# A change to a kernel

A Trainium2 kernel in raw Bass. Each change is traced through the code before it is run; then its result is given, and at the end why.

## The inputs

From the reference program:

~~~python
kernel_name = 'mk_gnn_preln_d2_gnn_r8_b7bef5'
~~~

The reference program's inputs, by name, type and shape:

~~~text
x: float32 [12500, 32]
src: int32 [200000]
dst: int32 [200000]
edge_attr_16: float32 [200000, 16]
L0_gnn_w1a: float32 [48, 96]
L0_gnn_b1a: float32 [96]
L0_gnn_w1b: float32 [96, 96]
L0_gnn_b1b: float32 [96]
L0_gnn_w2a: float32 [128, 48]
L0_gnn_b2a: float32 [48]
L0_gnn_w2b: float32 [48, 32]
L0_gnn_b2b: float32 [32]
~~~

## The kernel

This version passes the check below. Parts that the changes do not touch are left out, as marked.

~~~python
from contextlib import ExitStack
import concourse.bass as bass
from concourse import mybir
FP32 = mybir.dt.float32
BF16 = mybir.dt.bfloat16
FP16 = mybir.dt.float16
FP8 = mybir.dt.float8e3
U8 = mybir.dt.uint8
I32 = mybir.dt.int32
ALU = mybir.AluOpType
ACT = mybir.ActivationFunctionType
AX = mybir.AxisListType
P = 128
N = 12500
E = 200000
DN = 32
DE = 16
DI = DN + DE
DH = 2 * DI
# ... lines 20 to 22 left out
J = -(-N // P)
NP = P * J
NL = N - P * (J - 1)
G = 16
T = 1568
EP = P * T
EL = E - (P - 1) * T
PAD_NODE = NP - 1
BITS = 7
ROUND = 12582912.0
# ... lines 33 to 38 stand in the diff
WINDOWS = NP // WD
WG = P // WD
WC = WD * J
TD = T + SLOTS * G
assert P == 1 << BITS and WD == 1 << WBITS and T == J * G and WC <= 512 and T % G == 0 and NP > N and EP >= E and J % ZB == 0 and ZW <= 512
# ... lines 44 to 49 left out
class Dram:
    def __init__(self, nc):
        dram = lambda name, shape, dt=FP32: nc.dram_tensor(name, shape, dt).ap()
# ... lines 53 to 59 stand in the diff
    def __init__(self, nc, ctx, dram, tag):
        self.tag, self.dram = tag, dram
        sb = lambda name, shape, dt=FP32: ctx.enter_context(nc.sbuf_tensor(f"{name}_{tag}", shape, dt))
        self.banks = ctx.enter_context(nc.psum_tensor(f"banks_{tag}", [P, 8, 512], FP32))
        self.x = sb("x_nodes", [P, J * DN])
        self.h = sb("h_nodes", [P, J * DN])
# ... lines 66 to 71 stand in the diff
        self.iota = sb("iota_row", [P, P])
        self.iota16 = sb("iota_row16", [P, P], BF16)
        self.ident = sb("identity", [P, P])
        self.zeros = sb("zeros", [P, 512])
        self.zeros16 = sb("zeros16", [P, P], BF16)
# ... lines 77 to 84 left out
        sb = lambda name, shape, dt=FP32: ctx.enter_context(nc.sbuf_tensor(f"{name}_{tag}", shape, dt))
        self.src = sb("src_ends", [P, T], I32)
        self.dst = sb("dst_ends", [P, T], I32)
        self.src_part = sb("src_part", [P, T])
        self.src_place = sb("src_place", [P, T])
        self.dst_part = sb("dst_part", [P, T])
        self.dst_place = sb("dst_place", [P, T])
def setup(nc, b, edges, ins):
    with ExitStack() as ctx:
        sem = lambda name: ctx.enter_context(nc.semaphore(f"{name}_{b.tag}"))
        sb = lambda name, shape, dt=FP32: ctx.enter_context(nc.sbuf_tensor(f"{name}_{b.tag}", shape, dt))
        filled, loaded, attrs_copied, iotas, ident_made, split = (
            sem("filled"), sem("loaded"), sem("attrs_copied"), sem("iotas"), sem("ident_made"), sem("split"))
# ... lines 98 to 100 left out
        block = ctx.enter_context(nc.Block())
# ... lines 102 to 127 left out
        def _(pool):
            nc.gpsimd.iota(iota_i[:, :], pattern=[[1, P]], base=0, channel_multiplier=0).then_inc(iotas, 1)
            nc.gpsimd.memset(b.ident[:, :], 0.0).then_inc(ident_made, 1)
            pool.wait_ge(ident_made, 1)
            nc.gpsimd.affine_select(out=b.ident[:, :], in_=b.ident[:, :], compare_op=ALU.not_equal, fill=1.0,
                                    base=0, pattern=[[-1, P]], channel_multiplier=1).then_inc(ident_made, 1)
            pool.wait_ge(ident_made, 2)
# ... lines 135 to 156 left out
def inverse_root(nc, dve, root, value, term, done, n):
    nc.vector.reciprocal(root, root).then_inc(done, 1)
    dve.wait_ge(done, n + 1)
    nc.vector.tensor_tensor(term, root, root, ALU.mult).then_inc(done, 1)
    dve.wait_ge(done, n + 2)
    nc.vector.tensor_tensor(term, term, value, ALU.mult).then_inc(done, 1)
    dve.wait_ge(done, n + 3)
    nc.vector.tensor_scalar(term, term, -0.5, 1.5, ALU.mult, ALU.add).then_inc(done, 1)
    dve.wait_ge(done, n + 4)
    nc.vector.tensor_tensor(root, root, term, ALU.mult).then_inc(done, 1)
    dve.wait_ge(done, n + 5)
def layer_norm_relu(nc, b, tag):
    tag = f"{tag}_{b.tag}"
    with ExitStack() as ctx:
        done = ctx.enter_context(nc.semaphore(f"ln_done_{tag}"))
        rooted = ctx.enter_context(nc.semaphore(f"ln_rooted_{tag}"))
        mean = ctx.enter_context(nc.sbuf_tensor(f"ln_mean_{tag}", [P, J], FP32))
        var = ctx.enter_context(nc.sbuf_tensor(f"ln_var_{tag}", [P, J], FP32))
        term = ctx.enter_context(nc.sbuf_tensor(f"ln_newton_{tag}", [P, J], FP32))
        square = ctx.enter_context(nc.sbuf_tensor(f"ln_square_{tag}", [P, J * DN], FP32))
        block = ctx.enter_context(nc.Block())
# ... lines 178 to 199 left out
        def _(act):
            act.wait_ge(done, 6)
            nc.scalar.sqrt(mean[:, :], var[:, :]).then_inc(rooted, 1)
def store_table(nc, b, tile):
    tag = b.tag
    with nc.semaphore(f"table_stored_{tag}") as stored, nc.Block() as block:
        @block.sync
# ... lines 207 to 266 stand in the diff
    sums_to = per_node(agg_tile[:, :], DH + 1) if messages else per_node(b.f[:, :])
    with nc.Block() as block:
        @block.gpsimd
        def _(pool):
            with pool.Fori(0, T // G) as i:
                pool.wait_ge(s["idx_ready"], i + 1)
                pool.sem_inc(s["taken"], 1)
                for c in range(G):
                    pool.indirect_dma_start(out=rows[:, c, 0:DN], out_offset=None, in_=b.dram.table,
                                            in_offset=bass.IndirectOffsetOnAxis(ap=idx[:, c:c + 1], axis=0)) \
                        .then_inc(s["gathered"], 16)
                pool.wait_ge(s["gathered"], (i + 1) * (G * 16))
                pool.sem_inc(s["rows_ready"], 1)
            pool.inc_swdge_sem([s["gathered"]], [T * 16], mode="sub")
        if messages:
            @block.sync
            def _(sp):
                attrs = b.dram.attrs.rearrange("(p t) d -> p t d", t=T)
                with sp.Fori(0, T // G) as i:
                    sp.wait_ge(s["idx_ready"], i + 1)
                    sp.sem_inc(s["taken"], 1)
                    sp.dma_start(rows[:, :, DN:DI], attrs[:, bass.ds(i * G, G), :]).then_inc(s["attrs"], 16)
                    sp.wait_ge(s["attrs"], (i + 1) * 16)
                    sp.sem_inc(s["attrs_ready"], 1)
            @block.scalar
            def _(act):
                with act.Fori(0, T // G) as i:
                    for c in range(0, G, 2):
                        act.wait_ge(s["turned"], i * (G // 2) + c // 2 + 1)
                        nc.scalar.copy(turn[:, :], work[:, 0:P]).then_inc(s["turn_read"], 1)
# ... lines 297 to 312 left out
                        nc.vector.tensor_scalar(msg[:, r, :], work[:, 256:256 + DN], 0.0, None, ALU.max).then_inc(s["mix_read"], 1)
# ... lines 314 to 330 left out
            def zero(z, **flags):
                return nc.tensor.matmul(sums[:, z, 0:ZW], b.zeros[:, 0:P], b.zeros[:, 0:ZW], skip_group_check=True, **flags)
# ... lines 333 to 335 left out
            pe.sem_inc(s["mix_read"], 1)
# ... lines 337 to 359 left out
def node_mlp(nc, b, agg_tile):
    B = 2
    with ExitStack() as ctx:
        tag = b.tag
        sem = lambda name: ctx.enter_context(nc.semaphore(f"mlp_{name}_{tag}"))
        staged, turned, turn_read, agg_mixed, agg_read, hidden, hidden_read, out_made, out_added, filled = (
            sem("staged"), sem("tiles_turned"), sem("tiles_turn_read"), sem("agg_mixed"), sem("agg_mix_read"),
            sem("hidden_made"), sem("hidden_read"), sem("out_made"), sem("out_added"), sem("mid_filled"))
        agg_in = ctx.enter_context(nc.sbuf_tensor(f"agg_in_{tag}", [P, B, DH + 1], FP32))
        h_in = ctx.enter_context(nc.sbuf_tensor(f"h_in_{tag}", [P, B, DN], FP32))
        agg_t = ctx.enter_context(nc.sbuf_tensor(f"agg_t_{tag}", [DH + 1, B * P], FP32))
        h_t = ctx.enter_context(nc.sbuf_tensor(f"h_t_{tag}", [DN, B * P], FP32))
        mix = ctx.enter_context(nc.sbuf_tensor(f"agg_mix_{tag}", [DH, B * P], FP32))
        mid = ctx.enter_context(nc.sbuf_tensor(f"mid_{tag}", [P, B * P], FP32))
        block = ctx.enter_context(nc.Block())
# ... lines 375 to 398 left out
        def _(act):
            act.wait_ge(filled, 2)
            with act.Fori(0, J // B) as i:
                act.wait_ge(agg_mixed, i + 1)
                nc.scalar.copy(mix[:, :], ps[0:DH, 1, 0:B * P]).then_inc(agg_read, 1)
                act.wait_ge(hidden, i + 1)
                nc.scalar.activation(mid[0:DI, :], ps[0:DI, 2, 0:B * P], ACT.Relu, bias=b.b2a[:, :]).then_inc(hidden_read, 1)
# ... lines 406 to 432 left out
        sb = lambda name, shape, dt=FP32: ctx.enter_context(nc.sbuf_tensor(f"any_{name}", shape, dt))
        tiles = (sb("idx", [P, G], I32), sb("rows", [P, G, 64]), sb("turn", [P, P]), sb("msg", [P, 2, DN]),
                 sb("part_hot", [P, 2, P]), sb("spread", [P, 2, J * DN]), sb("w_third", [P, DN]))
# ... lines 436 to 448 left out
            def _(dve):
                nc.vector.tensor_copy(b.f[:, :], b.h[:, :]).then_inc(s["scaled"], 1)
                dve.wait_ge(s["scaled"], 1)
# ... lines 452 to 455 left out
                def _(dve):
                    nc.vector.tensor_tensor(per_node(spread[:, 0, :]), per_node(b.f[:, :]), spread_over(b.src_norm[:, :]),
                                            ALU.mult).then_inc(s["scaled"], 1)
                @block.sync
                def _(sp):
                    sp.wait_ge(s["scaled"], 1)
                    sp.dma_start(b.dram.table.rearrange("(p j) d -> p (j d)", j=J), spread[:, 0, :]).then_inc(s["stored"], 16)
                    sp.wait_ge(s["stored"], 16)
# ... lines 464 to 468 left out
                def _(dve):
                    combine(nc, dve, b, s["scaled"])
            start_again()
def combine(nc, dve, b, scaled):
# ... lines 473 to 476 left out
    nc.vector.scalar_tensor_tensor(out=b.f[:, :], in0=b.h[:, :], scalar=ALPHA, in1=b.f[:, :], op0=ALU.mult,
                                   op1=ALU.add).then_inc(scaled, 1)
    dve.wait_ge(scaled, 3)
def store_result(nc, b, out):
    with nc.semaphore(f"result_added_{b.tag}") as added, nc.semaphore(f"result_stored_{b.tag}") as stored, nc.Block() as block:
        @block.vector
        def _(dve):
            nc.vector.tensor_tensor(b.f[:, :], b.f[:, :], b.x[:, :], ALU.add).then_inc(added, 1)
        @block.sync
        def _(sp):
            sp.wait_ge(added, 1)
            sp.dma_start(out[0:P * (J - 1), :].rearrange("(j p) d -> p j d", p=P), per_node(b.f[:, :])[:, 0:J - 1, :]).then_inc(stored, 16)
# ... lines 489 to 501 stand in the diff
        inner = sb("dst_in_window", [P, T], I32)
        window_f, inner_f = sb("dst_window_f", [P, T]), sb("dst_in_window_f", [P, T])
        next_i, next_f = sb("next_first_int", [P, 1], I32), sb("next_first", [P, 1])
# ... lines 505 to 511 stand in the diff
        def _(pool):
            nc.gpsimd.memset(ones[:, :], 1.0).then_inc(tri, 1)
            nc.gpsimd.memset(below[:, :], 1.0).then_inc(tri, 1)
# ... lines 515 to 520 stand in the diff
            sp.dma_start(next_i[0:P - 2, :], ins["dst"][T:T * (P - 1)].rearrange("(p t) -> p t", t=T)[:, 0:1],
                         allow_slow_non_contiguous=True).then_inc(first_in, 16)
            sp.dma_start(next_i[P - 2:P - 1, :], ins["dst"][T * (P - 1):T * (P - 1) + 1].rearrange("(p t) -> p t", t=1)) \
                .then_inc(first_in, 16)
# ... lines 525 to 533 stand in the diff
            n = [0]
            def step(ins_):
                n[0] += 1
                ins_.then_inc(made, 1)
                dve.wait_ge(made, n[0])
# ... lines 539 to 566 left out
            nc.vector.tensor_copy(column[:, :], start[:, :]).then_inc(counted, 1)
            step(nc.vector.tensor_tensor(last[:, :], start[:, :], b.in_deg[:, :], ALU.add))
            step(nc.vector.tensor_scalar(last[:, :], last[:, :], -1.0, 0.0, ALU.add, ALU.max))
            step(nc.vector.tensor_scalar(part[:, :], last[:, :], 1.0 / T, 0.5 / T - 0.5, ALU.mult, ALU.add))
            step(nc.vector.tensor_scalar(part[:, :], part[:, :], ROUND, None, ALU.add))
            step(nc.vector.tensor_scalar(part[:, :], part[:, :], ROUND, None, ALU.subtract))
# ... lines 573 to 590 stand in the diff
        sem = lambda name: ctx.enter_context(nc.semaphore(f"{name}_{b.tag}"))
        sb = lambda name, shape, dt=FP32: ctx.enter_context(nc.sbuf_tensor(f"{name}_{b.tag}", shape, dt))
        gathered = [sem(f"gathered{s}") for s in range(SLOTS)]
        attrs_in = [sem(f"attrs_in{s}") for s in range(SLOTS)]
        keys_in = [sem(f"keys_in{s}") for s in range(SLOTS)]
        sums_out = [sem(f"sums_out{s}") for s in range(SLOTS)]
        counts_out = [sem(f"counts_out{s}") for s in range(SLOTS)]
# ... lines 598 to 628 stand in the diff
                    pool.sem_inc(taken, 1)
                    for c in range(G):
                        pool.indirect_dma_start(out=rows[:, s, c, 0:DN], out_offset=None, in_=b.dram.table,
                                                in_offset=bass.IndirectOffsetOnAxis(ap=idx[:, s, c:c + 1], axis=0)) \
# ... lines 633 to 643 stand in the diff
                sp.dma_start(b.dram.counts[bass.ds(at, 1)].rearrange("a p j c -> (a p) (j c)"),
                             stage[:, s, :, :].rearrange("p j c -> p (j c)")).then_inc(counts_out[s], 16)
            with sp.Fori(0, n_loops) as i:
                for s in range(SLOTS):
                    g = i * SLOTS + s
                    sp.wait_ge(turned, (g + 1) * Q)
                    sp.sem_inc(passed, 1)
                    sp.dma_start(rows[:, s, :, DN:DI], attrs[:, bass.ds(g * G, G), :]).then_inc(attrs_in[s], 16)
                    sp.wait_ge(summed, g * G + G + 1)
                    sp.sem_inc(passed, 1)
# ... lines 654 to 667 stand in the diff
                store(s, J + s)
            for s in range(SLOTS):
                sp.wait_ge(sums_out[s], (n_loops + 1) * 16)
                sp.wait_ge(counts_out[s], (n_loops + 1) * 16)
        @block.vector
        def _(dve):
            nc.vector.memset(rows[:, :, :, DN:64], 0.0).then_inc(filled, 1)
# ... lines 675 to 715 stand in the diff
            with act.Fori(0, n_loops) as i:
                for s in range(SLOTS):
# ... lines 718 to 724 stand in the diff
                        nc.scalar.activation(to, of, ACT.Copy, scale=0.5, saturate=True).then_inc(count_read, 1)
# ... lines 726 to 781 stand in the diff
        sem = lambda name: ctx.enter_context(nc.semaphore(f"{name}_{b.tag}"))
        sb = lambda name, shape, dt=FP32: ctx.enter_context(nc.sbuf_tensor(f"{name}_{b.tag}", shape, dt))
        fetched = [sem(f"fetched{s}") for s in range(SLOTS)]
        pointed, copied, has_made, spread_made, carried, added, passed = (
            sem("pointed"), sem("copied"), sem("has_made"), sem("carry_spread"), sem("carried"), sem("carry_added"),
            sem("fetch_passed"))
# ... lines 788 to 790 left out
        block = ctx.enter_context(nc.Block())
# ... lines 792 to 794 left out
        def _(pool):
            with pool.Fori(0, J // (C * SLOTS)) as i:
                for s in range(SLOTS):
# ... lines 798 to 803 left out
                    for c in range(C):
                        pool.indirect_dma_start(out=got[:, s, c, :], out_offset=None, in_=rows_of,
                                                in_offset=bass.IndirectOffsetOnAxis(ap=idx[:, s, c:c + 1], axis=0)) \
# ... lines 807 to 836 left out
        def _(pe):
            for third in range(DH // DN):
                pe.wait_ge(spread_made, third + 1)
                if third:
                    pe.wait_ge(added, third * ZB)
                for z in range(ZB):
                    last = nc.tensor.matmul(b.banks[:, z, 0:ZW], end_hot[:, :], spread[:, z * ZW:(z + 1) * ZW],
                                            start=True, stop=True)
                last.then_inc(carried, 1)
SPLITS = 3
WF = SPLITS * DN + 1
TILES = 4
HEAD = J % TILES
BLOCKS = J // TILES
KC = 14
CHUNKS = J // KC
assert HEAD == 2 and BLOCKS % 2 == 0 and J % KC == 0
def propagate(nc, b, exact):
    with ExitStack() as ctx:
        sem = lambda name: ctx.enter_context(nc.semaphore(f"{name}_{b.tag}"))
        sb = lambda name, shape, dt=FP32: ctx.enter_context(nc.sbuf_tensor(f"{name}_{b.tag}", shape, dt))
        chunk_in = [sem(f"chunk_in{k}") for k in range(CHUNKS)]
        head_in, prepared, started, swept, drained, folded, fresh, passed, chain, stacked = (
            sem("head_in"), sem("prop_prepared"), sem("prop_started"), sem("chunk_used"), sem("block_drained"),
            sem("block_folded"), sem("parts_fresh"), sem("sweep_passed"), sem("fresh_chain"), sem("stack_made"))
# ... lines 862 to 870 left out
        block = ctx.enter_context(nc.Block())
        SWEEP, FOLD = (0, 1), (2, 3)
# ... lines 873 to 940 left out
                def step(ins_):
                    steps[0] += 1
                    ins_.then_inc(chain, 1)
                    dve.wait_ge(chain, n * CHAIN + steps[0])
# ... lines 945 to 1021 left out
def needs_general(nc, b, exact, unsorted, flag):
    with nc.semaphore("flag_made") as made, nc.semaphore("flag_turned") as turned, \
            nc.sbuf_tensor("bad_rows", [P, 2], FP32) as bad, nc.Block() as block:
        @block.vector
        def _(dve):
# ... lines 1027 to 1033 left out
            dve.wait_ge(made, 4)
            nc.vector.tensor_copy(flag[:, :], bad[0:1, 1:2]).then_inc(made, 1)
            dve.wait_ge(made, 5)
        @block.tensor
        def _(pe):
            pe.wait_ge(made, 3)
            nc.tensor.matmul(b.banks[0:1, 0, 0:P], bad[:, 0:1], b.ident[:, :], start=True, stop=True).then_inc(turned, 1)
def general_way(nc, ins, out, dram):
    with ExitStack() as ctx:
        b = Kept(nc, ctx, dram, "any")
# ... lines 1044 to 1050 stand in the diff
    with ExitStack() as ctx:
        b = Kept(nc, ctx, dram, "fast")
        exact = ctx.enter_context(nc.sbuf_tensor("counts_exact", [P, J], FP32))
        unsorted = ctx.enter_context(nc.sbuf_tensor("unsorted", [P, 1], FP32))
        with ExitStack() as edge_ctx:
# ... lines 1056 to 1067 stand in the diff
        layer_norm_relu(nc, b, "mid")
        propagate(nc, b, exact)
        needs_general(nc, b, exact, unsorted, flag)
        store_result(nc, b, out)
def program(nc, ins, out):
    dram = Dram(nc)
    with nc.sbuf_tensor("general_flag", [1, 1], I32) as flag:
# ... lines 1075 to 1081 left out
def kernel(**inputs):
# ... lines 1083 to 1086 left out
    arrays, ins = {}, {}
    for name in INPUTS:
        a = np.ascontiguousarray(inputs[name])
        arrays[f"in_{name}"] = a
        ins[name] = nc.dram_tensor(f"in_{name}", a.shape, mybir.dt.from_np(a.dtype), kind="ExternalInput").ap()
# ... lines 1092 to 1095 left out
~~~

## The check

Each version is built for the chip and then run in the instruction-level simulator with its race detector on. The run must end, and the outputs must be finite and agree with the reference within bounds. A version can fail by a data race, a semaphore race, a deadlock, NaN or inf, wrong values, a read of memory that it has not written, or a refusal by the build. The simulator fills memory that was never written with NaN and refuses most reads of bytes that still belong to an earlier tile.

## Change 1, to the kernel above

~~~diff
--- before.py
+++ after.py
@@ -33,6 +33,7 @@
 ZB = 7
 ZJ = J // ZB
 ZW = ZJ * DN
+PLACES_HERE = 6
 SLOTS = 2
 WD = 4
 WBITS = 2
@@ -53,7 +54,6 @@
         self.table = dram("row_table", (NP, DN))
         self.attrs = dram("attrs_padded", (EP, DE))
         self.keys = dram("edge_keys", (EP, 2))
-        self.starts = dram("window_starts", (1, WINDOWS), I32)
         self.running = dram("running_sums", (P, TD, DH))
         self.counts = dram("edge_counts", (J + SLOTS, P, J, P), U8)
 class Kept:
@@ -66,6 +66,7 @@
         self.f = sb("f_nodes", [P, J * DN])
         self.in_deg = sb("in_deg", [P, J])
         self.in_cap = sb("in_cap", [P, J])
+        self.out_cap = sb("out_cap", [P, J])
         self.in_inv = sb("in_inv", [P, J])
         self.src_norm = sb("src_norm", [P, J])
         self.dst_norm = sb("dst_norm", [P, J])
@@ -207,60 +208,79 @@
         def _(sp):
             sp.dma_start(b.dram.table.rearrange("(p j) d -> p (j d)", j=J), tile[:, :]).then_inc(stored, 16)
             sp.wait_ge(stored, 16)
-def degrees(nc, b, edges):
+def degrees(nc, b, edges, sides):
     with ExitStack() as ctx:
         sem = lambda name: ctx.enter_context(nc.semaphore(f"{name}_{b.tag}"))
         sb = lambda name, shape, dt=FP32: ctx.enter_context(nc.sbuf_tensor(f"{name}_{b.tag}", shape, dt))
-        hot, used, summed, normed = sem("hot_made"), sem("hot_used"), sem("deg_summed"), sem("deg_normed")
-        rooted = sem("deg_rooted")
-        term, out_cap = sb("deg_newton", [P, J]), sb("out_cap", [P, J])
-        part_hot = sb("part_hot", [P, 2, 2, G // 2, P], BF16)
-        place_hot = sb("place_hot", [P, 2, 2, G // 2, J], BF16)
+        hot, stages, place_made, used, summed, normed, rooted = (sem("hot_made"), sem("places_staged"), sem("place_hot_made"), sem("hot_used"), sem("deg_summed"),
+                                                         sem("deg_normed"), sem("deg_rooted"))
+        term = sb("deg_newton", [P, J])
+        part_hot = sb("part_hot", [P, 2, sides, G // 2, P], BF16)
+        place_hot = sb("place_hot", [P, 2, sides, G // 2, J], BF16)
+        staged = sb("places_staged", [P, 2, sides, G // 2])
         count = b.banks
         block = ctx.enter_context(nc.Block())
         H = G // 2
+        ends = ((edges.dst_part, edges.dst_place), (edges.src_part, edges.src_place))[0:sides]
+        norms = ((b.in_cap, b.dst_norm), (b.out_cap, b.src_norm))[0:sides]
+        @block.gpsimd
+        def _(pool):
+            with pool.Fori(0, T // G) as i:
+                for s in range(2):
+                    pool.wait_ge(used, i * 2 + s + 1)
+                    for k, (_, place) in enumerate(ends):
+                        nc.gpsimd.tensor_copy(staged[:, s, k, :], place[:, bass.ds((i * 2 + s) * H, H)]).then_inc(stages, 1)
+                        pool.wait_ge(stages, (i * 2 + s) * (2 * sides) + (2 * k + 1))
+                        pool.sem_inc(stages, 1)
+                        for c in range(PLACES_HERE, H):
+                            nc.gpsimd.tensor_scalar(place_hot[:, s, k, c, :], b.iota16[:, 0:J], staged[:, s, k, c:c + 1],
+                                                    None, ALU.is_equal).then_inc(place_made, 1)
         @block.vector
         def _(dve):
             with dve.Fori(0, T // G) as i:
                 for s in range(2):
                     dve.wait_ge(used, i * 2 + s + 1)
-                    for k, (part, place) in enumerate(((edges.dst_part, edges.dst_place), (edges.src_part, edges.src_place))):
+                    for k, (part, place) in enumerate(ends):
                         for c in range(H):
                             col = bass.ds((i * 2 + s) * H + c, 1)
                             nc.vector.tensor_scalar(part_hot[:, s, k, c, :], b.iota16[:, :], part[:, col], None,
                                                     ALU.is_equal).then_inc(hot, 1)
-                            nc.vector.tensor_scalar(place_hot[:, s, k, c, :], b.iota16[:, 0:J], place[:, col], None,
-                                                    ALU.is_equal).then_inc(hot, 1)
+                            if c < PLACES_HERE:
+                                nc.vector.tensor_scalar(place_hot[:, s, k, c, :], b.iota16[:, 0:J], place[:, col], None,
+                                                        ALU.is_equal).then_inc(hot, 1)
             dve.wait_ge(summed, 1)
             nc.vector.tensor_copy(b.in_deg[:, :], count[:, 0, 0:J]).then_inc(normed, 1)
-            nc.vector.tensor_scalar(b.in_cap[:, :], count[:, 0, 0:J], 1.0, None, ALU.max).then_inc(normed, 1)
-            nc.vector.tensor_scalar(out_cap[:, :], count[:, 1, 0:J], 1.0, None, ALU.max).then_inc(normed, 1)
-            dve.wait_ge(normed, 3)
+            for k, (cap, _) in enumerate(norms):
+                nc.vector.tensor_scalar(cap[:, :], count[:, k, 0:J], 1.0, None, ALU.max).then_inc(normed, 1)
+            dve.wait_ge(normed, 1 + sides)
             nc.vector.reciprocal(b.in_inv[:, :], b.in_cap[:, :]).then_inc(normed, 1)
-            dve.wait_ge(rooted, 2)
-            inverse_root(nc, dve, b.src_norm[:, :], out_cap[:, :], term[:, :], normed, 4)
-            inverse_root(nc, dve, b.dst_norm[:, :], b.in_cap[:, :], term[:, :], normed, 9)
+            dve.wait_ge(rooted, sides)
+            for k, (cap, norm) in enumerate(norms):
+                inverse_root(nc, dve, norm[:, :], cap[:, :], term[:, :], normed, 2 + sides + 5 * k)
         @block.scalar
         def _(act):
-            act.wait_ge(normed, 3)
-            nc.scalar.sqrt(b.src_norm[:, :], out_cap[:, :]).then_inc(rooted, 1)
-            nc.scalar.sqrt(b.dst_norm[:, :], b.in_cap[:, :]).then_inc(rooted, 1)
+            act.wait_ge(normed, 1 + sides)
+            for cap, norm in norms:
+                nc.scalar.sqrt(norm[:, :], cap[:, :]).then_inc(rooted, 1)
         @block.tensor
         def _(pe):
             zero = lambda k, **flags: nc.tensor.matmul(count[:, k, 0:J], b.zeros16[:, 0:P], b.zeros16[:, 0:J],
                                                        skip_group_check=True, **flags)
-            zero(0, start=True, stop=False)
-            zero(1, start=True, stop=False).then_inc(used, 2)
+            for k in range(sides):
+                last = zero(k, start=True, stop=False)
+            last.then_inc(used, 2)
             with pe.Fori(0, T // G) as i:
                 for s in range(2):
-                    pe.wait_ge(hot, (i * 2 + s + 1) * 4 * H)
-                    for k in range(2):
+                    pe.wait_ge(hot, (i * 2 + s + 1) * (sides * (H + PLACES_HERE)))
+                    pe.wait_ge(place_made, (i * 2 + s + 1) * (sides * (H - PLACES_HERE)))
+                    for k in range(sides):
                         for c in range(H):
                             last = nc.tensor.matmul(count[:, k, 0:J], part_hot[:, s, k, c, :], place_hot[:, s, k, c, :],
                                                     start=False, stop=False, skip_group_check=True)
                     last.then_inc(used, 1)
-            zero(0, start=False, stop=True)
-            zero(1, start=False, stop=True).then_inc(summed, 1)
+            for k in range(sides):
+                last = zero(k, start=False, stop=True)
+            last.then_inc(summed, 1)
 def edge_sums(nc, b, edges, agg_tile, messages, s, tiles, third=None):
     idx, rows, turn, msg, part_hot, spread, w_third = tiles
     sums, work = b.banks, b.banks[:, ZB, :]
@@ -489,13 +509,13 @@
             sp.dma_start(out[P * (J - 1):N, :], b.f[0:NL, (J - 1) * DN:J * DN]).then_inc(stored, 16)
             sp.wait_ge(stored, 32)
 def prepare_sorted(nc, b, edges, ins, kept):
-    same, cont, last_row, unsorted = kept
+    same, cont, last_row, window_row, unsorted = kept
     with ExitStack() as ctx:
         sem = lambda name: ctx.enter_context(nc.semaphore(f"{name}_{b.tag}"))
         sb = lambda name, shape, dt=FP32: ctx.enter_context(nc.sbuf_tensor(f"{name}_{b.tag}", shape, dt))
-        made, keyed, first_in, summed, counted, moved, starts_out, starts_in, tri = (
+        made, keyed, first_in, summed, counted, moved, tri = (
             sem("prep_made"), sem("keys_made"), sem("next_first_in"), sem("below_summed"), sem("prep_counted"),
-            sem("keys_stored"), sem("starts_stored"), sem("starts_turned"), sem("triangle_made"))
+            sem("keys_stored"), sem("triangle_made"))
         node = sb("dst_number", [P, T])
         keys = sb("keys", [P, T, 2])
         window = sb("dst_window", [P, T], I32)
@@ -505,7 +525,7 @@
         below, ones = sb("triangle", [P, P]), sb("ones", [P, P])
         column, through = sb("column_count", [P, J]), sb("columns_through", [P, J])
         start, last = sb("node_start", [P, J]), sb("node_last", [P, J])
-        part, turned_starts = sb("last_part", [P, J]), sb("turned_starts", [J, WG], I32)
+        part, first_of = sb("last_part", [P, J]), sb("first_of_window", [P, WG])
         drop = sb("drop_any", [P, T])
         block = ctx.enter_context(nc.Block())
         @block.gpsimd
@@ -515,6 +535,11 @@
             pool.wait_ge(tri, 2)
             nc.gpsimd.affine_select(out=below[:, :], in_=below[:, :], compare_op=ALU.is_gt, fill=0.0, base=0,
                                     pattern=[[1, P]], channel_multiplier=-1).then_inc(tri, 1)
+            nc.gpsimd.memset(first_of[:, :], 0.0).then_inc(tri, 1)
+            nc.gpsimd.memset(window_row[:, :], 0).then_inc(tri, 1)
+            pool.wait_ge(tri, 5)
+            nc.gpsimd.affine_select(out=first_of[:, :], in_=first_of[:, :], compare_op=ALU.not_equal, fill=2.0, base=0,
+                                    pattern=[[-WD, WG]], channel_multiplier=1).then_inc(tri, 1)
         @block.sync
         def _(sp):
             sp.wait_ge(made, 1)
@@ -525,9 +550,6 @@
             sp.wait_ge(keyed, 2)
             sp.dma_start(b.dram.keys.rearrange("(p t) k -> p (t k)", t=T), keys[:, :, :].rearrange("p t k -> p (t k)")) \
                 .then_inc(moved, 16)
-            sp.wait_ge(starts_in, 1)
-            sp.dma_start(b.dram.starts.rearrange("a (j w) -> (a j) w", w=WG), turned_starts[:, :]).then_inc(starts_out, 16)
-            sp.wait_ge(starts_out, 16)
             sp.wait_ge(moved, 16)
         @block.vector
         def _(dve):
@@ -573,18 +595,16 @@
             step(nc.vector.tensor_scalar(part[:, :], part[:, :], float(TD - T), float(TD - T), ALU.mult, ALU.add))
             step(nc.vector.tensor_tensor(last_row[:, :], last[:, :], part[:, :], ALU.add))
             dve.wait_ge(summed, 2)
-            step(nc.vector.tensor_copy(turned_starts[:, :].unsqueeze(2),
-                                       b.banks[0:J, 2, 0:P].rearrange("j (w d) -> j w d", d=WD)[:, :, 0:1]))
-            dve.sem_inc(starts_in, 1)
+            step(nc.vector.tensor_copy(window_row[:, 0:J], b.banks[0:WG, 2, 0:J]))
             dve.wait_ge(keyed, 2)
         @block.tensor
         def _(pe):
-            pe.wait_ge(tri, 3)
+            pe.wait_ge(tri, 6)
             nc.tensor.matmul(b.banks[:, 0, 0:J], below[:, :], b.in_deg[:, :], start=True, stop=True)
             nc.tensor.matmul(b.banks[:, 1, 0:J], ones[:, :], b.in_deg[:, :], start=True, stop=True).then_inc(summed, 1)
             pe.wait_ge(counted, 1)
-            nc.tensor.transpose(b.banks[0:J, 2, 0:P], start[:, :], b.ident[:, :]).then_inc(summed, 1)
-def messages_and_counts(nc, b, edges, same, tail):
+            nc.tensor.matmul(b.banks[0:WG, 2, 0:J], first_of[:, :], start[:, :], start=True, stop=True).then_inc(summed, 1)
+def messages_and_counts(nc, b, edges, same, window_row, tail):
     Q = 4
     QC, QW = G // Q, WG // Q
     with ExitStack() as ctx:
@@ -598,31 +618,49 @@
         indexed, taken, passed, turned, turn_read, mixed, mix_read, summed = (
             sem("indexed"), sem("rows_taken"), sem("passed"), sem("pairs_turned"), sem("pairs_read"), sem("mixed"),
             sem("mix_read"), sem("run_summed"))
-        hot, counted, count_read, local_made, filled, starts_in, tailed = (
-            sem("window_hot"), sem("window_counted"), sem("counts_read"), sem("keys_local"), sem("loop_filled"),
-            sem("starts_loaded"), sem("tail_kept"))
+        hot, hot_used, counted, count_read, local_made, filled, keys_pointed, keys_turned, tailed, rooted, all_summed = (
+            sem("window_hot"), sem("window_hot_used"), sem("window_counted"), sem("counts_read"), sem("keys_local"), sem("loop_filled"),
+            sem("keys_pointed"), sem("keys_turned"), sem("tail_kept"), sem("out_rooted"), sem("all_summed"))
         idx = sb("idx", [P, SLOTS, G], I32)
         rows = sb("rows", [P, SLOTS, G, 64])
         turn = sb("turn", [P, 2, 2 * P])
         sums = sb("run_sums", [P, SLOTS, G, DH])
-        starts = sb("starts", [1, WINDOWS], I32)
-        keys = sb("window_keys", [P, SLOTS, WG, 2])
+        key_idx = sb("key_idx", [WG, SLOTS], I32)
+        raw_keys = sb("raw_keys", [P, SLOTS, P, 2])
+        keys = sb("window_keys", [P, SLOTS, WG])
         local = sb("local_keys", [P, SLOTS, WG])
+        term = sb("out_newton", [P, J])
         base = sb("window_base", [P, 1])
         iota_i, iota_w = sb("iota_wide_int", [P, WC], I32), sb("iota_wide", [P, WC], FP16)
         part_hot = sb("window_src_hot", [P, 2, QW, P], BF16)
         place_hot = sb("window_place_hot", [P, 2, QW, WC], BF16)
         stage = sb("count_stage", [P, SLOTS, J, P], U8)
         block = ctx.enter_context(nc.Block())
-        T_BANK, M_BANK, C_BANK = (0, 1), 2, (4, 6)
+        T_BANK, S_BANK, M_BANK, C_BANK = 0, 1, 2, (4, 6)
+        KEYS_AT = 400
         n_loops = J // SLOTS
         @block.gpsimd
         def _(pool):
             nc.gpsimd.iota(iota_i[:, :], pattern=[[1, WC]], base=0, channel_multiplier=0).then_inc(filled, 1)
+            def fetch_keys(s, group):
+                nc.gpsimd.tensor_copy(key_idx[:, s:s + 1], window_row[:, group]).then_inc(keys_pointed, 1)
+                pool.wait_ge(keys_pointed, group_number + 1)
+                pool.sem_inc(taken, 1)
+                pool.indirect_dma_start(out=raw_keys[0:WG, s, :, :].rearrange("p e k -> p (e k)"), out_offset=None,
+                                        in_=b.dram.keys.rearrange("e (k a) -> (e k) a", a=1),
+                                        in_offset=bass.IndirectOffsetOnAxis(ap=key_idx[:, s:s + 1], axis=0)).then_inc(keys_in[s], 16)
+            pool.wait_ge(filled, 8)
+            group_number = 0
+            fetch_keys(0, slice(0, 1))
             with pool.Fori(0, n_loops) as i:
                 for s in range(SLOTS):
                     g = i * SLOTS + s
                     pool.wait_ge(turned, (g + 1) * Q)
+                    pool.sem_inc(taken, 1)
+                    pool.wait_ge(keys_turned, g + 1)
+                    pool.sem_inc(taken, 1)
+                    group_number = g + 1
+                    fetch_keys(1 - s, bass.ds(g + 1, 1))
                     pool.sem_inc(taken, 1)
                     nc.gpsimd.tensor_copy(idx[:, s, :], edges.src[:, bass.ds(g * G, G)]).then_inc(indexed, 1)
                     pool.wait_ge(indexed, g + 1)
@@ -633,11 +671,8 @@
                             .then_inc(gathered[s], 16)
         @block.sync
         def _(sp):
-            sp.dma_start(starts[:, :], b.dram.starts).then_inc(starts_in, 16)
-            sp.wait_ge(starts_in, 16)
             attrs = b.dram.attrs.rearrange("(p t) d -> p t d", t=T)
-            firsts = [sp.alloc_register(f"window_first{w}") for w in range(8)]
-            sp.wait_ge(filled, 6)
+            sp.wait_ge(filled, 8)
             def store(s, at):
                 sp.dma_start(b.dram.running[:, bass.ds(at * G, G) if not isinstance(at, int) else slice(at * G, (at + 1) * G), :],
                              sums[:, s, :, :]).then_inc(sums_out[s], 16)
@@ -654,14 +689,6 @@
                     sp.wait_ge(count_read, (g + 1) * (WG // 2))
                     sp.sem_inc(passed, 1)
                     store(s, g)
-                    sp.wait_ge(hot, (g + 1) * (2 * WG))
-                    sp.sem_inc(passed, 1)
-                    for w in range(0, WG, 8):
-                        for k in range(0, 8, 4):
-                            sp.reg_load(firsts[k:k + 4], starts[0:1, bass.ds(g * WG + (w + k), 4)])
-                        for k in range(8):
-                            first = sp.snap(firsts[k], min_val=0, max_val=E)
-                            sp.dma_start(keys[:, s, w + k, :], b.dram.keys[bass.ds(first, P), :]).then_inc(keys_in[s], 16)
             for s in range(SLOTS):
                 sp.wait_ge(summed, SLOTS * G + J * G - (SLOTS - 1 - s) * G)
                 sp.wait_ge(count_read, (SLOTS + J - (SLOTS - 1 - s)) * (WG // 2))
@@ -675,41 +702,51 @@
             nc.vector.memset(sums[:, :, :, :], 0.0).then_inc(filled, 1)
             nc.vector.memset(stage[:, :, :, :], 0).then_inc(filled, 1)
             nc.vector.memset(base[:, :], 0.0).then_inc(filled, 1)
-            dve.wait_ge(filled, 5)
+            nc.vector.memset(raw_keys[:, :, :, :], 0.0).then_inc(filled, 1)
+            dve.wait_ge(filled, 6)
             nc.vector.memset(rows[:, :, :, DI:DI + 1], 1.0).then_inc(filled, 1)
             nc.vector.tensor_copy(iota_w[:, :], iota_i[:, :]).then_inc(filled, 1)
-            dve.wait_ge(filled, 7)
+            dve.wait_ge(filled, 8)
             dve.sem_inc(hot, SLOTS * 2 * WG)
             dve.sem_inc(summed, SLOTS * G)
             with dve.Fori(0, n_loops) as i:
                 for s in range(SLOTS):
                     g = i * SLOTS + s
-                    dve.wait_ge(keys_in[s], (i + 1) * (WG * 16))
-                    nc.vector.tensor_scalar(local[:, s, :].unsqueeze(2), keys[:, s, :, 1:2], base[:, :], None,
+                    dve.wait_ge(keys_turned, g + 2)
+                    nc.vector.tensor_copy(keys[:, s, :], b.banks[:, M_BANK, KEYS_AT:KEYS_AT + WG]).then_inc(local_made, 1)
+                    nc.vector.tensor_scalar(local[:, s, :], b.banks[:, M_BANK, KEYS_AT + WG:KEYS_AT + 2 * WG], base[:, :], None,
                                             ALU.subtract).then_inc(local_made, 1)
-                    dve.wait_ge(local_made, g * 2 + 1)
+                    dve.wait_ge(local_made, g * 3 + 2)
                     nc.vector.tensor_scalar(base[:, :], base[:, :], float(WG * WC), None, ALU.add).then_inc(local_made, 1)
                     for q in range(Q):
-                        dve.wait_ge(counted, g * (WG // 2) + (q + 1) * (QW // 2))
+                        dve.wait_ge(hot_used, g * (WG // 2) + (q + 1) * (QW // 2))
                         for w in range(QW):
                             k = q * QW + w
-                            nc.vector.tensor_scalar(part_hot[:, q % 2, w, :], b.iota16[:, :], keys[:, s, k, 0:1], None,
+                            nc.vector.tensor_scalar(part_hot[:, q % 2, w, :], b.iota16[:, :], keys[:, s, k:k + 1], None,
                                                     ALU.is_equal).then_inc(hot, 1)
                             nc.vector.tensor_scalar(place_hot[:, q % 2, w, :], iota_w[:, :], float(k * WC), local[:, s, k:k + 1],
                                                     ALU.add, ALU.is_equal).then_inc(hot, 1)
-                        for c in range(q * QC, (q + 1) * QC):
+                            if w < QW - QC:
+                                continue
+                            c = q * QC + w - (QW - QC)
                             if c % QC == 0:
-                                dve.wait_ge(mix_read, g * Q + q + 2)
+                                dve.wait_ge(mix_read, g * Q + (q + 2))
                             before = sums[:, s, c - 1, :] if c else sums[:, 1 - s, G - 1, :]
-                            dve.wait_ge(summed, SLOTS * G + g * G + c)
+                            dve.wait_ge(summed, g * G + (SLOTS * G + c))
                             nc.vector.scalar_tensor_tensor(out=sums[:, s, c, :], in0=before, scalar=same[:, bass.ds(g * G + c, 1)],
                                                            in1=sums[:, s, c, :], op0=ALU.mult, op1=ALU.add).then_inc(summed, 1)
             dve.wait_ge(summed, SLOTS * G + T)
             nc.vector.tensor_copy(tail[:, :], sums[:, SLOTS - 1, G - 1, :]).then_inc(tailed, 1)
-            dve.wait_ge(tailed, 1)
+            dve.wait_ge(all_summed, 1)
+            nc.vector.tensor_reduce(b.src_norm[:, :], b.banks[:, S_BANK, 0:WC].rearrange("p (j d) -> p j d", d=WD), AX.X,
+                                    ALU.add).then_inc(tailed, 1)
+            dve.wait_ge(tailed, 2)
+            nc.vector.tensor_scalar(b.out_cap[:, :], b.src_norm[:, :], 1.0, None, ALU.max).then_inc(tailed, 1)
+            dve.wait_ge(rooted, 1)
+            inverse_root(nc, dve, b.src_norm[:, :], b.out_cap[:, :], term[:, :], tailed, 3)
         @block.scalar
         def _(act):
-            act.wait_ge(filled, 7)
+            act.wait_ge(filled, 8)
             act.sem_inc(turn_read, 1)
             act.sem_inc(mix_read, 1)
             act.sem_inc(count_read, SLOTS * (WG // 2))
@@ -718,7 +755,7 @@
                     g = i * SLOTS + s
                     def read_counts(r):
                         at = C_BANK[r % 2]
-                        act.wait_ge(counted, SLOTS * (QW // 2) + g * (WG // 2) + (r + 1))
+                        act.wait_ge(counted, g * (WG // 2) + (r + 1))
                         act.sem_inc(passed, 1)
                         to = stage[:, s, :, 2 * r * WD:(2 * r + 2) * WD].bitcast(FP8).rearrange("p j (w d) -> p w j d", d=WD)
                         of = b.banks[:, at:at + 2, 0:WC].rearrange("p w (j d) -> p w j d", d=WD)
@@ -726,56 +763,92 @@
                     act.wait_ge(counts_out[s], (i + 1) * 16)
                     act.wait_ge(sums_out[s], (i + 1) * 16)
                     act.sem_inc(passed, 1)
-                    for q in range(Q):
-                        m = q % 2
+                    def keep_turned(q):
                         act.wait_ge(turned, SLOTS * Q + g * Q + (q + 1))
-                        nc.scalar.copy(turn[:, m, :], b.banks[:, T_BANK[m], 0:2 * P]).then_inc(turn_read, 1)
-                        read_counts(q * (QW // 2))
-                        read_counts(q * (QW // 2) + 1)
+                        nc.scalar.copy(turn[:, q % 2, :], b.banks[:, T_BANK, 0:2 * P]).then_inc(turn_read, 1)
+                    def relu_messages(q):
                         act.wait_ge(mixed, 2 * g * Q + 2 * (q + 1))
                         nc.scalar.activation(sums[:, s, q * QC:(q + 1) * QC, :].rearrange("p (k o) d -> p o k d", o=2),
                                              b.banks[:, M_BANK:M_BANK + 2, 0:QC // 2 * DH].rearrange("p o (k d) -> p o k d", d=DH),
                                              ACT.Relu).then_inc(mix_read, 1)
-                        read_counts(q * (QW // 2) + 2)
-                        read_counts(q * (QW // 2) + 3)
+                    keep_turned(0)
+                    relu_messages(0)
+                    for r in range(WG // 2):
+                        read_counts(r)
+                        q, at = divmod(r, QW // 2)
+                        if q < Q - 1 and at == 1:
+                            keep_turned(q + 1)
+                        if q < Q - 1 and at == 2:
+                            relu_messages(q + 1)
+            act.wait_ge(tailed, 3)
+            nc.scalar.sqrt(b.src_norm[:, :], b.out_cap[:, :]).then_inc(rooted, 1)
         @block.tensor
         def _(pe):
+            pe.sem_inc(hot_used, SLOTS * (QW // 2))
+            def turn_keys(s):
+                for k in range(2):
+                    last = nc.tensor.matmul(b.banks[:, M_BANK, KEYS_AT + k * WG:KEYS_AT + (k + 1) * WG], raw_keys[:, s, :, k],
+                                            b.ident[:, 0:WG], start=True, stop=True, skip_group_check=True)
+                last.then_inc(keys_turned, 1)
+            nc.tensor.matmul(b.banks[:, S_BANK, 0:P], b.zeros16[:, :], b.zeros16[:, :], start=True, stop=False, skip_group_check=True)
+            for at in range(P, WC, P):
+                nc.tensor.matmul(b.banks[:, S_BANK, at:min(at + P, WC)], b.zeros16[:, :], b.zeros16[:, 0:min(P, WC - at)],
+                                 start=True, stop=False, skip_group_check=True)
+            pe.sem_inc(keys_turned, 1)
+            pe.wait_ge(keys_in[0], 16)
+            turn_keys(0)
             pe.sem_inc(turned, SLOTS * Q)
-            pe.sem_inc(counted, SLOTS * (QW // 2))
             with pe.Fori(0, n_loops) as i:
                 for s in range(SLOTS):
                     g = i * SLOTS + s
                     def count(r):
+                        m = (r // (QW // 2)) % 2
                         pe.wait_ge(hot, SLOTS * 2 * WG + g * (2 * WG) + 4 * (r + 1))
                         pe.wait_ge(count_read, g * (WG // 2) + (r + WG - 1))
                         for k in range(2):
                             w = (2 * r + k) % QW
-                            m = (r // (QW // 2)) % 2
                             last = nc.tensor.matmul(b.banks[:, C_BANK[r % 2] + k, 0:WC], part_hot[:, m, w, :],
                                                     place_hot[:, m, w, :], start=True, stop=True)
                         last.then_inc(counted, 1)
+                        for k in range(2):
+                            w = (2 * r + k) % QW
+                            last = nc.tensor.matmul(b.banks[:, S_BANK, 0:WC], part_hot[:, m, w, :], place_hot[:, m, w, :],
+                                                    start=False, stop=False, skip_group_check=True)
+                        last.then_inc(hot_used, 1)
                     pe.wait_ge(gathered[s], (i + 1) * (G * 16))
                     pe.wait_ge(attrs_in[s], (i + 1) * 16)
-                    for q in range(Q):
-                        m = q % 2
+                    def turn_rows(q):
                         for k in range(QC // 2):
                             c = q * QC + 2 * k
-                            last = nc.tensor.transpose(b.banks[:, T_BANK[m], k * P:(k + 1) * P],
+                            last = nc.tensor.transpose(b.banks[:, T_BANK, k * P:(k + 1) * P],
                                                        rows[:, s, c:c + 2, :].rearrange("p c d -> p (c d)"), b.ident[:, :])
                         last.then_inc(turned, 1)
-                        count(q * (QW // 2))
-                        count(q * (QW // 2) + 1)
+                    def mix(q):
                         pe.wait_ge(turn_read, g * Q + (q + 2))
                         pe.wait_ge(mix_read, g * Q + (q + 1))
+                        if q == 0:
+                            pe.wait_ge(local_made, g * 3 + 2)
+                        if q == Q - 1:
+                            pe.wait_ge(keys_in[1 - s], (i + (1 + s)) * 16)
+                            turn_keys(1 - s)
                         for k in range(QC):
                             at = 64 * (k % 2)
                             last = nc.tensor.matmul(b.banks[:, M_BANK + k % 2, k // 2 * DH:(k // 2 + 1) * DH],
-                                                    turn[at:at + DI + 1, m, (k // 2) * P:(k // 2 + 1) * P],
+                                                    turn[at:at + DI + 1, q % 2, (k // 2) * P:(k // 2 + 1) * P],
                                                     b.w1a[at:at + DI + 1, :], start=True, stop=True)
                             if k >= QC - 2:
                                 last.then_inc(mixed, 1)
-                        count(q * (QW // 2) + 2)
-                        count(q * (QW // 2) + 3)
+                    turn_rows(0)
+                    mix(0)
+                    for r in range(WG // 2):
+                        count(r)
+                        q, at = divmod(r, QW // 2)
+                        if q < Q - 1 and at == 1:
+                            turn_rows(q + 1)
+                        if q < Q - 1 and at == 2:
+                            mix(q + 1)
+            nc.tensor.matmul(b.banks[:, S_BANK, 0:P], b.zeros16[:, :], b.zeros16[:, :], start=False, stop=True,
+                             skip_group_check=True).then_inc(all_summed, 1)
 def sums_of_nodes(nc, b, edges, agg_tile, cont, last_row, tail):
     C = 7
     with ExitStack() as ctx:
@@ -1044,7 +1117,7 @@
         edges = Edges(nc, ctx, "any")
         agg_tile = ctx.enter_context(nc.sbuf_tensor("agg_nodes_any", [P, J * (DH + 1)], FP32))
         setup(nc, b, edges, ins)
-        degrees(nc, b, edges)
+        degrees(nc, b, edges, 2)
         general_layers(nc, b, edges, agg_tile)
         store_result(nc, b, out)
 def fast_way(nc, ins, out, dram, flag):
@@ -1056,12 +1129,13 @@
             sb = lambda name, shape: edge_ctx.enter_context(nc.sbuf_tensor(name, shape, FP32))
             edges = Edges(nc, edge_ctx, "fast")
             same, cont, last_row, tail = sb("same_target", [P, T]), sb("run_goes_on", [P, 1]), sb("last_row", [P, J]), sb("last_sums", [P, DH])
+            window_row = edge_ctx.enter_context(nc.sbuf_tensor("window_row", [WG, J + SLOTS], I32))
             setup(nc, b, edges, ins)
-            degrees(nc, b, edges)
+            degrees(nc, b, edges, 1)
             layer_norm_relu(nc, b, "in")
             store_table(nc, b, b.h)
-            prepare_sorted(nc, b, edges, ins, (same, cont, last_row, unsorted))
-            messages_and_counts(nc, b, edges, same, tail)
+            prepare_sorted(nc, b, edges, ins, (same, cont, last_row, window_row, unsorted))
+            messages_and_counts(nc, b, edges, same, window_row, tail)
             agg_tile = sb("agg_nodes_fast", [P, J * (DH + 1)])
             sums_of_nodes(nc, b, edges, agg_tile, cont, last_row, tail)
             node_mlp(nc, b, agg_tile)
~~~

### Trace

1. Hunks in order.
   - `PLACES_HERE`; `dram.starts` dropped; `out_cap` moves to `Kept`.
   - `degrees(sides)`: GpSimd builds place columns 6 and 7 through `staged`, with semaphores `stages` and `place_made`.
   - `prepare_sorted`: `first_of` matmul into bank 2, `window_row` replaces the stored starts.
   - `messages_and_counts`: keys by indirect DMA into `raw_keys`, turned by PE into bank 2 columns 400:464; T_BANK is bank 0 only; S_BANK is bank 1; `hot_used`, `keys_pointed`, `keys_turned`, `rooted`, `all_summed`; the loops on PE, ACT and DVE are reordered.
   - Callers: `degrees` takes 2 or 1, `window_row` is passed on.

2. Constants: J=98, T=1568, WG=32, WC=392, Q=4, QC=4, QW=8, H=8, n_loops=49.

3. `degrees`, GpSimd. Half-step n, side k: `stages` stands at n·2·sides+2k, the copy makes it 2k+1, the wait asks 2k+1, then `sem_inc` evens it. `staged[:, s]` is rewritten at n+2 after `used` ≥ n+3; `used` starts at 2, so matmuls of half-step n are done, and these waited `place_made` ≥ (n+1)·sides·2. DVE increments `hot` 8+6=14 per side, and PE asks `sides * (H + PLACES_HERE)`. Columns 0-5 and 6-7 are disjoint. All GpSimd operands are in SBUF, so the PSUM ban stated in the Trainium skill (PSUM) is not met.

4. `degrees`, norms. Sides 1: `normed` is 2 after the cap, 3 after the reciprocal, and `inverse_root` gets n=3. Sides 2: 3, 4, then n=4 and 9. ACT waits `1 + sides`. All agree. In the fast way `src_norm` must then come from `messages_and_counts`.

5. `prepare_sorted`. `tri`: memsets 2, select 3, memsets 5, select 6; PE waits 6. `first_of` gets 2.0 where p−4w=0, so the matmul gives `2*start[4w, j]` at [w, j], at most 400000, exact in fp32. `window_row[:, 0:J]` is written by DVE after `summed` 2, behind the GpSimd memset through PE's `tri` wait. Columns 98 and 99 stay 0.

6. Key fetch. The source view is one element wide, so index 2·start points at the key pair's first word, and each of 32 output partitions takes 256 contiguous words. Does it leave the tensor? The last row is at most 200000+128=200128, below EP=200704, and `keys` is stored whole with `moved` awaited. The output being wider than a source row is unusual; nothing printed refuses it.

7. Slots of `raw_keys` and `key_idx`. `keys_turned` is 1 from `sem_inc`, 2 after group 0's turn, g+2 after group g's. At group g GpSimd waits g+1, meaning group g−1 is turned, then refills slot 1−s. `keys_pointed` waits `group_number + 1` = g+2, the count after that copy. PE waits `(i + (1 + s)) * 16`: for s=0 fetch i+1 of slot 1, for s=1 fetch i+2 of slot 0. At g=97 it asks 800; groups 0,2,…,98 give 50·16=800, and column 98 is a zeroed one. No later fetch of the slot can fill a wait early, since it needs the previous turn.

8. Unwritten rows? DVE memsets `raw_keys`; `filled` reaches 1+5=6, then 8. GpSimd waits 8 before fetching, and PE sees that through `keys_in[0]`. Partitions 32-127 are zeros, so ident multiplies no NaN. The output [edge, window] equals the old key layout.

9. Bank 2 collision. `turn_keys` for g+1 is followed by mix(3) writes to banks 2 and 3. Can DVE read the keys during those? DVE first finishes group g's q=3, which waits `mix_read` g·4+5, relu(3) of that group, hence after mix(3). Next, mix(0) of g+1 waits `local_made` ≥ 3(g+1)+2, both DVE reads. mix(3) waits relu(2) before `turn_keys`. The skill's rule that any two engines in one bank and quadrant collide is thus respected. Data survives the later start flags, which clear bits only (Trainium skill, PSUM).

10. Bank 0 alone. `turn_rows(q+1)` follows mix(q), which waited `turn_read` g·4+q+2, ACT's copy of q. `turn[:, q%2]` is rewritten after relu(q−1), behind mix(q−2). Closed.

11. Bank 1. Four start matmuls: each clears the whole bank's bits, so only columns 384:392 keep theirs. The first count overwrites the cleared columns, the rest add onto zero; both give the right sum. Does a later start spoil it? The others target banks 0, 2, 3 and 4-7. The closing stop names only columns 0:128, with `skip_group_check=True`; stop changes no data.

12. Hot buffers. `hot_used` starts at 8; DVE at q=2 of group 0 waits 12, the first four counts, which read half 0. The S_BANK matmuls precede that increment. `counted` loses its initial 8, and ACT's wait loses it too. `count_read` starts at 32; count n asks n+31, so read n−2 is done.

13. Deadlock in the new order? Group 0: PE turn 0, mix 0 (needs keys, `local_made` 2, ACT copy), counts 0 and 1, turn 1, count 2. Count 2 needs window 5, behind DVE's c=0 at w=4, which waits relu(0); ACT does that before `read_counts(0)`. PE mix 1 needs ACT's copy 1, after reads 0 and 1. DVE q=1, w=4 needs relu(1), after read 2, after count 2. q=2 needs counts 0-3. Last: count 10, mix 3, relu 3, then DVE's q=3 sums and counts 14, 15. GpSimd waits `turned` (g+1)·4, groups up to g−2. The removed sync waits guarded only the old key DMAs. No cycle.

14. `summed`: w=4..7 gives c=q·4..q·4+3, waits 32+16g+c as before. `base` is updated after `local` by a wait on 3g+2; its next read comes behind DVE waits on PE work that needed later DVE increments.

15. Tail. The reduction over d of [j, d] gives the out-degree; `tailed` is 2, then 3, ACT's sqrt waits 3, `inverse_root` has n=3. This matches the exact-path condition of at most 128 edges per window; the unsorted or overfull case is decided by lines left out.

16. SBUF: `starts` (12544 B) goes, `raw_keys` (2048 B) comes; no growth there. The riskiest access is DVE's read of keys in bank 2, closed by the `mix_read` and `local_made` waits. The wide gather row stays a small doubt. The forecast is a pass.

Verdict before the run: it passes the check (chance of passing: 80 in 100).

### Result

The version passed the check.

## Why change 1 passed

A near version failed with a semaphore race:

~~~text
SemaphoreRace: Pool (I-602) waits for semaphore $147 keys_turned_fast >= 1, which can be met by PE (I-1656) (incremented it to 1) and also by PE (I-1658) (incremented it to 2): on hardware the wait may pass after either.
~~~

From that version to this one (the hunks that bear on the fault; 7 others are left out):

~~~diff
--- before.py
+++ after.py
@@ -788,35 +795,38 @@
                 nc.tensor.matmul(b.banks[:, S_BANK, at:min(at + P, WC)], b.zeros16[:, :], b.zeros16[:, 0:min(P, WC - at)],
                                  start=True, stop=False, skip_group_check=True)
+            pe.sem_inc(keys_turned, 1)
             pe.wait_ge(keys_in[0], 16)
             turn_keys(0)
             pe.sem_inc(turned, SLOTS * Q)
-            pe.sem_inc(keys_turned, 1)
             with pe.Fori(0, n_loops) as i:
                 for s in range(SLOTS):
                     g = i * SLOTS + s
                     def count(r):
+                        m = (r // (QW // 2)) % 2
                         pe.wait_ge(hot, SLOTS * 2 * WG + g * (2 * WG) + 4 * (r + 1))
                         pe.wait_ge(count_read, g * (WG // 2) + (r + WG - 1))
                         for k in range(2):
                             w = (2 * r + k) % QW
-                            m = (r // (QW // 2)) % 2
-                            nc.tensor.matmul(b.banks[:, C_BANK[r % 2] + k, 0:WC], part_hot[:, m, w, :],
-                                             place_hot[:, m, w, :], start=True, stop=True)
+                            last = nc.tensor.matmul(b.banks[:, C_BANK[r % 2] + k, 0:WC], part_hot[:, m, w, :],
+                                                    place_hot[:, m, w, :], start=True, stop=True)
+                        last.then_inc(counted, 1)
+                        for k in range(2):
+                            w = (2 * r + k) % QW
                             last = nc.tensor.matmul(b.banks[:, S_BANK, 0:WC], part_hot[:, m, w, :], place_hot[:, m, w, :],
                                                     start=False, stop=False, skip_group_check=True)
-                        last.then_inc(counted, 1)
+                        last.then_inc(hot_used, 1)
                     pe.wait_ge(gathered[s], (i + 1) * (G * 16))
                     pe.wait_ge(attrs_in[s], (i + 1) * 16)
-                    for q in range(Q):
-                        m = q % 2
+                    def turn_rows(q):
                         for k in range(QC // 2):
                             c = q * QC + 2 * k
-                            last = nc.tensor.transpose(b.banks[:, T_BANK, (2 * m + k) * P:(2 * m + k + 1) * P],
+                            last = nc.tensor.transpose(b.banks[:, T_BANK, k * P:(k + 1) * P],
                                                        rows[:, s, c:c + 2, :].rearrange("p c d -> p (c d)"), b.ident[:, :])
                         last.then_inc(turned, 1)
-                        count(q * (QW // 2))
-                        count(q * (QW // 2) + 1)
+                    def mix(q):
                         pe.wait_ge(turn_read, g * Q + (q + 2))
                         pe.wait_ge(mix_read, g * Q + (q + 1))
+                        if q == 0:
+                            pe.wait_ge(local_made, g * 3 + 2)
                         if q == Q - 1:
                             pe.wait_ge(keys_in[1 - s], (i + (1 + s)) * 16)
~~~

The weakest point is the start of `keys_turned` on PE. Two PE increments open it: a bare `pe.sem_inc(keys_turned, 1)` and the one on the last matmul of `turn_keys(0)`.

In the near version the bare increment came after `turn_keys(0)`. The message says Pool's wait for 1 can be met by PE (I-1656) or by PE (I-1658). These are likely the matmul and the bare increment. The Trainium skill's PSUM page gives the rule: the sequencer waits only for earlier instructions to be dispatched, so a bare increment can fire while a matmul is in flight. Neither order was fixed.

In this version `pe.sem_inc(keys_turned, 1)` stands before `pe.wait_ge(keys_in[0], 16)` and `turn_keys(0)`. The sequencer executes it before the matmul is issued, so 1 comes only from it and 2 only from the turn. Each later turn raises `keys_turned` on a PE matmul, and matmuls complete in program order, so later values are ordered too.

`pe.wait_ge(local_made, g * 3 + 2)` in `mix(0)` is also new against the near version. It keeps PE's writes to bank 2 off DVE's reads of the keys there. A fault from its absence is not run.

On a chip. No chip run of this version is shown, and a pass in the simulator leaves that open.

The trace in hindsight. The forecast was right. Steps 7, 9 and 13 decided it: slot and count order, bank 2, and the absence of a cycle, and their numbers recount. Step 7 wrote "`keys_turned` is 1 from `sem_inc`, 2 after group 0's turn" without asking what orders the two, so the near version's fault was passed over. Step 9 did find the `local_made` protection. Step 15 left the unsorted or overfull case to lines left out. The result settles step 6's doubt about the wide gather row for the build and simulator only.

To carry over. When a bare `sem_inc` and an engine instruction on the same queue raise one semaphore and a wait counts only one of them, check that the bare one is issued first, that a wait on the instruction's completion or an explicit drain separates them, or that the one not counted is ordered after the wait, since a later bare increment does not by itself follow completion.
